# A change to a kernel

A Trainium2 kernel in raw Bass. Each change is traced through the code before it is run; then its result is given, and at the end why.

## The inputs

The reference program's inputs, by name, type and shape:

~~~text
x: float32 [6250, 96]
src: int32 [206250]
dst: int32 [206250]
edge_attr_32: float32 [206250, 32]
edge_attr_4: float32 [206250, 4]
L0_gnn_We: float32 [32, 96]
L0_gnn_be: float32 [96]
L0_gnn_W1: float32 [96, 96]
L0_gnn_b1: float32 [96]
L0_gnn_W2: float32 [96, 96]
L0_gnn_b2: float32 [96]
L0_gnn_gamma: float32 [96]
L0_gnn_beta: float32 [96]
L1_gnn_W_node: float32 [96, 96]
L1_gnn_b_node: float32 [96]
L1_gnn_g_node: float32 [96]
L1_gnn_beta_node: float32 [96]
L1_gnn_W_edge: float32 [4, 96]
L1_gnn_b_edge: float32 [96]
L1_gnn_g_edge: float32 [96]
L1_gnn_beta_edge: float32 [96]
L1_gnn_W_msg: float32 [288, 96]
L1_gnn_b_msg: float32 [96]
L1_gnn_g_msg: float32 [96]
L1_gnn_beta_msg: float32 [96]
~~~

## The kernel

This version passes the check below. Parts that the changes do not touch are left out, as marked.

~~~python
from contextlib import ExitStack
import concourse.bass as bass
from concourse import mybir
N = 6250
E = 206250
F = 96
D0 = 32
D1 = 4
P = 128
EPS = 1e-5
GROUP = 4
MACRO = GROUP * P
TILES = -(-E // P)
MACROS = -(-TILES // GROUP)
SLOTS = 3
UNROLL = 2 * SLOTS
ROUNDS = (MACROS - 1) // UNROLL
UNIT = SLOTS * MACRO
EPAD = -(-MACROS // SLOTS) * UNIT
PARTS = 3
SPLIT = (D1 + 1) * EPAD // P // 2
WINDOW = P - F - 1
NODE_TILES = -(-N // P)
ROWS = (NODE_TILES + 1) * P
# ... lines 25 to 28 left out
COMBINES = -(-NODE_TILES // COMBINE)
FEATURED = NODE_TILES - 1
COMBINED = FEATURED + COMBINES
# ... lines 32 to 35 left out
def build(nc, x, x_t, src_tiles, dst_tiles, dst_first, dst_row, ea32_blocks, ea4_rows,
# ... lines 37 to 39 left out
    ds = bass.ds
    u_table = nc.dram_tensor("u_table", [ROWS, F], fp32, kind="Internal").ap()
    v_table = nc.dram_tensor("v_table", [ROWS, F], fp32, kind="Internal").ap()
    ea4_parts = nc.dram_tensor("ea4_parts", [PARTS * (D1 + 1), EPAD], bf16, kind="Internal").ap()
    sum_table = [nc.dram_tensor(f"sum_table{n}", [ROWS, F + 1], fp32, kind="Internal").ap() for n in range(2)]
    ctx = ExitStack()
    with ctx:
        def sb(name, shape, dt=fp32):
            return ctx.enter_context(nc.sbuf_tensor(name, shape, dt))
        def sem(name):
            return ctx.enter_context(nc.semaphore(name))
# ... lines 51 to 57 left out
        work_b = wide_room[:, 0:ROWS]
        work_a = wide_room[:, ROWS:2 * ROWS]
# ... lines 60 to 68 left out
        ea4 = [sb(f"ea4_{s}", [PARTS * PARTS * (D1 + 1), UNIT], bf16) for s in range(2)]
        dst_b = [sb(f"dst_b{s}", [P, max(UNIT, TILES)], i32) for s in range(2)]
# ... lines 71 to 74 left out
        ea32 = [sb(f"ea32_{s}", [D0 + 1, MACRO]) for s in range(SLOTS)]
        edge_in = [sb(f"edge_in{s}", [P, MACRO]) for s in range(2)]
        edge_w = [sb(f"edge_w{s}", [P, F]) for s in range(SLOTS)]
        window = slice(F, F + WINDOW)
        we_s = sb("we_s", [D0 + 1, F])
        w1_s = sb("w1_s", [F, F])
        w2_s = sb("w2_s", [F, F])
# ... lines 82 to 87 stand in the diff
        wmsg_s = sb("wmsg_s", [F, 3, F])
        bmsg_s = sb("bmsg_s", [1, F])
# ... lines 90 to 104 left out
        before = sb("before", [P, P])
# ... lines 106 to 108 left out
        part = sb("part", [P, 1])
# ... lines 110 to 140 left out
        bank = [ctx.enter_context(nc.psum_tensor(f"bank{i}", [P, 512], fp32)) for i in range(8)]
# ... lines 142 to 144 left out
        eh_ps = [bank[6 + s] for s in range(2)]
        loaded_idx = sem("loaded_idx")
# ... lines 147 to 152 stand in the diff
        dve_step = sem("dve_step")
        first_ready = sem("first_ready")
        first_spread = sem("first_spread")
        window_counted = sem("window_counted")
        window_total = sem("window_total")
        flag_ready = sem("flag_ready")
        attr_in = [sem(f"attr_in{k}") for k in range(2)]
        part_ready = [sem(f"part_ready{k}") for k in range(2)]
        rest_ready = [sem(f"rest_ready{k}") for k in range(2)]
        parts_stored = sem("parts_stored")
        wedge_part = sem("wedge_part")
        wedge_ready = sem("wedge_ready")
        class Layer:
            def __init__(self, n):
# ... lines 167 to 169 left out
                self.ea4_in = [s(f"ea4_in{h}") for h in range(2)]
                self.onehot_ready = s("onehot_ready")
                self.edge_mm = s("edge_mm")
# ... lines 173 to 256 left out
        out_stored = [sem(f"out_stored{s}") for s in range(2)]
        z_bf = z[:, :].bitcast(bf16)
# ... lines 259 to 269 stand in the diff
                with eng.Fori(first, end) as q:
# ... lines 271 to 280 stand in the diff
        AHEAD = 3
        LAG = 2
        NODE_STEP = 2
        def past(m, k):
            return not (isinstance(m, int) and m < k)
# ... lines 286 to 289 left out
        def unit_of(q, h):
            return h // SLOTS % 2, q + (h // UNROLL + 1), h % SLOTS
        block = ctx.enter_context(nc.Block())
        @block.sync
        def _(sp):
            def load_sources(n, m, u):
                sp.dma_start(src_in[u][:, :], src_tiles[:, ds(m * GROUP, SLOTS * GROUP)]).then_inc(L[n].src_in[u], 16)
            def load_x():
                sp.dma_start(z[0:F, 0:N], x_t).then_inc(loaded_x, 16)
            def load_ea32(m, c):
                sp.dma_start(ea32[c][:, :], ea32_blocks[ds(m, 1), :, :].rearrange("a d e -> (a d) e")
# ... lines 301 to 303 left out
            attr = ea4_rows.rearrange("d e -> (d e)").rearrange("(p k c) -> p k c", p=P, k=2)
            for k, work in enumerate((work_a, work_b)):
# ... lines 306 to 311 stand in the diff
                           (bmsg_s, b_msg), (vec, node_vectors)):
                sp.dma_start(to[:, :], of).then_inc(loaded_w, 16)
            sp.dma_start(wmsg_s[:, :, :], w_msg.rearrange("(k p) f -> p k f", p=F)).then_inc(loaded_w, 16)
# ... lines 315 to 326 stand in the diff
                    u = h // SLOTS % 2
                    if past(m, UNROLL):
                        sp.wait_ge(s.pre_ready, m - SLOTS)
                    if past(m, UNROLL):
# ... lines 331 to 339 stand in the diff
                            sp.sem_inc(may_load, 1)
                        sp.dma_start(dst_b[u][window, 0:UNIT], dst_row[:, ds(m * MACRO, UNIT)].to_broadcast([WINDOW, UNIT])
                                     ).then_inc(s.dst_in[u], 16)
                def step(m, q, h, node_work):
# ... lines 344 to 346 left out
                    if past(m, SLOTS):
                        sp.wait_ge(s.pre_mm, m - (SLOTS - 1))
                        sp.sem_inc(may_load, 1)
# ... lines 350 to 363 stand in the diff
                    sp.wait_ge(s.src_in[u], 16)
# ... lines 365 to 370 stand in the diff
                             work_b[:, 0:ROWS // P * (F + 1)]).then_inc(s.g_cleared, 16)
                sp.wait_ge(s.g_cleared, 16)
                if n == 0:
                    def load_ea4(m):
                        for i in range(PARTS):
                            rows = slice(i * PARTS * (D1 + 1), (i + 1) * PARTS * (D1 + 1))
                            sp.dma_start(ea4[0][rows, 0:MACRO], ea4_parts[:, ds(m * MACRO, MACRO)]).then_inc(s.ea4_in[0], 16)
                    load_ea4(0)
                    with sp.Fori(1, MACROS) as m:
                        sp.wait_ge(s.edge_mm, m)
                        load_ea4(m)
                    sp.wait_ge(s.edge_mm, MACROS)
                with sp.Fori(0, MACROS) as m:
                    for g in range(GROUP):
                        sp.dma_start(g_src[:, :], src_tiles[:, ds(m * GROUP + g, 1)], allow_slow_non_contiguous=True).then_inc(s.g_in, 16)
                        sp.dma_start(g_dst[:, :], dst_tiles[:, ds(m * GROUP + g, 1)], allow_slow_non_contiguous=True).then_inc(s.g_in, 16)
                        sp.dma_start(g_row[:, :], dst_row[:, ds(m * MACRO + g * P, P)].to_broadcast([P, P])
                                     ).then_inc(s.g_in, 16)
                        if n == 0:
                            sp.dma_start(ea32[0][:, 0:P], ea32_blocks[ds(m, 1), :, g * P:(g + 1) * P]
                                         .rearrange("a d e -> (a d) e")).then_inc(s.g_in, 16)
                        else:
                            for i in range(PARTS):
                                rows = slice(i * PARTS * (D1 + 1), (i + 1) * PARTS * (D1 + 1))
                                sp.dma_start(ea4[0][rows, 0:P], ea4_parts[:, ds(m * MACRO + g * P, P)]).then_inc(s.g_in, 16)
# ... lines 396 to 414 left out
            for k, pairs in enumerate(STORES):
                t0, t1 = 2 * sum(STORES[:k]), 2 * sum(STORES[:k + 1])
                sp.wait_ge(rows_ready, t1 // 2)
                for work, table, stored in ((work_b, u_table, u_stored), (work_a, v_table, v_stored)):
                    sp.dma_start(table[t0 * P:t1 * P, :].rearrange("(t p) f -> p t f", p=P),
                                 work[:, t0 * F:t1 * F].rearrange("p (t f) -> p t f", f=F)).then_inc(stored, 16)
# ... lines 421 to 436 left out
        def _(pool):
# ... lines 438 to 455 left out
            def fast(n, table):
                s = L[n]
                def step(m, q, h, node_work):
                    u, filled, place = unit_of(q, h)
                    c = h % SLOTS
                    pool.wait_ge(s.src_in[u], filled * 16)
# ... lines 462 to 503 left out
            with pool.Else():
# ... lines 505 to 510 stand in the diff
                    act.wait_ge(s.edge_mm, m + 1)
                    if n == 1:
                        if past(m, 2):
                            act.wait_ge(s.pre_mm, m - 1)
                        nc.scalar.activation(edge_in[e][0:F, :], eh_ps[e][0:F, :], ACT.Relu).then_inc(s.edge_relu, 1)
                    else:
                        nc.scalar.activation(edge_in[e][0:F, :], eh_ps[e][0:F, :], ACT.Relu,
                                             accum_out=edge_sums[:, 0, ds(m, 1)]).then_inc(s.edge_relu, 1)
                        act.wait_ge(s.edge_relu, m + 1)
                        nc.scalar.activation(edge_in[e][0:F, :], edge_in[e][0:F, :], ACT.Square,
                                             accum_out=edge_sums[:, 1, ds(m, 1)]).then_inc(s.edge_sq, 1)
                def step(m, q, h, node_work):
# ... lines 523 to 526 left out
                    if past(m, SLOTS):
                        act.wait_ge(s.seg_mm, m - (SLOTS - 1))
                    nc.scalar.activation(msg[c][:, :, 0:F], gath[c][:, :, :], ACT.Relu).then_inc(s.msg_ready, 1)
                    if n == 1:
                        act.wait_ge(s.msg_ready, m + 1)
                        if past(m, SLOTS):
# ... lines 533 to 535 left out
                    if node_work == "features":
# ... lines 537 to 540 left out
                if n == 1:
                    act.wait_ge(v_stored, 16 * len(STORES))
# ... lines 543 to 549 stand in the diff
                nc.scalar.activation(z_tile[:, :], z[0:F, ds(t * P, P)], ACT.Copy).then_inc(z_tile_ready, 1)
            def node_features(t, done):
                act.wait_ge(nf_pre_ready, done + 1)
                nc.scalar.activation(work_a[:, ds(t * F, F)], nf_pre[:, :], ACT.Relu).then_inc(nf_relu, 1)
# ... lines 554 to 556 left out
                nc.scalar.activation(nf_sq[:, :], work_a[:, ds(t * F, F)], ACT.Square).then_inc(nf_squared, 1)
            def node_scale():
                act.wait_ge(nf_var, 1)
                nc.scalar.activation(st[:, 19:20], st[:, 18:19], ACT.Sqrt, bias=eps_s[0:F, :]).then_inc(nf_sd, 1)
            def general(n):
                s = L[n]
                if n == 1:
# ... lines 564 to 566 left out
                    with act.Fori(0, FEATURED) as t:
                        node_tile(t, t + 1)
# ... lines 569 to 574 stand in the diff
                                             accum_out=edge_sums[:, 0, ds(m, 1)]).then_inc(s.edge_relu, 1)
                        act.wait_ge(s.edge_relu, m + 1)
                        nc.scalar.activation(edge_in[0][0:F, :], edge_in[0][0:F, :], ACT.Square,
                                             accum_out=edge_sums[:, 1, ds(m, 1)]).then_inc(s.edge_sq, 1)
                with act.Fori(0, TILES) as t:
                    if n == 1:
                        act.wait_ge(s.edge_mm, t + 1)
                        nc.scalar.activation(edge_in[0][0:F, 0:P], eh_ps[0][0:F, 0:P], ACT.Relu).then_inc(s.edge_relu, 1)
                    act.wait_ge(s.pre_ready, t + 1)
                    nc.scalar.activation(msg[0][:, 0, 0:F], gath[0][:, 0, :], ACT.Relu).then_inc(s.msg_ready, 1)
# ... lines 585 to 599 stand in the diff
                fast(0)
# ... lines 601 to 607 stand in the diff
                o, w = CHUNKS[c]
                act.wait_ge(w2_mm, c + 1)
                nc.scalar.activation(work_a[0:F, o:o + w], bank[4 + c % 2][0:F, 0:w], ACT.Identity,
                                     bias=vec[:, B2:B2 + 1]).then_inc(h2_ready, 1)
            for c, (o, w) in enumerate(CHUNKS):
                act.wait_ge(w1_mm, c + 1)
                nc.scalar.activation(work_b[0:F, o:o + w], bank[c % 2][0:F, 0:w], ACT.Relu,
# ... lines 615 to 622 left out
            def batch_normed(c):
                o, w = CHUNKS[c]
                nc.scalar.activation(work_a[0:F, o:o + w], work_a[0:F, o:o + w], ACT.Relu, scale=st[:, 5:6],
                                     bias=st[:, 6:7]).then_inc(y_ready, 1)
            def normed(k):
                act.wait_ge(zscale_ready, k + 1)
                for t in (2 * k, 2 * k + 1):
                    rows = wide_room[:, t * F:(t + 1) * F]
# ... lines 631 to 664 left out
            for k, (t0, nt) in enumerate(FIN):
# ... lines 666 to 673 left out
        def _(dve):
            chain = [0]
            def link(ins):
# ... lines 677 to 682 stand in the diff
            nc.vector.memset(sq_sum[:, :, :], 0.0).then_inc(L[1].sq_added, 1)
            nc.vector.memset(nf_sums[:, :, :], 0.0).then_inc(nf_added, 2)
# ... lines 685 to 687 left out
            link(nc.vector.tensor_scalar(part_w[:, :], part[:, :], float(F), None, ALU.subtract))
            dve.wait_ge(first_spread, 1)
            link(nc.vector.tensor_copy(first_all[:, :], bank[0][:, 0:MACROS]))
            link(nc.vector.tensor_tensor(rel[:, :].rearrange("p (m g) -> p m g", g=GROUP),
                                         dst_i[:, 0:TILES].rearrange("p (m g) -> p m g", g=GROUP),
                                         first_all[:, :].unsqueeze(2).to_broadcast([P, MACROS, GROUP]), ALU.subtract))
            above, inside = (dst_b[k][:, 0:TILES].bitcast(fp32) for k in range(2))
            link(nc.vector.tensor_scalar(above, rel[:, :], 0.0, None, ALU.is_ge))
            nc.vector.scalar_tensor_tensor(inside, rel[:, :], float(WINDOW), above, ALU.is_lt,
                                           ALU.mult, accum_out=in_window[:, :]).then_inc(window_counted, 1)
            dve.wait_ge(window_total, 1)
# ... lines 699 to 730 stand in the diff
            def fast(n):
                s = L[n]
                height = F + 1 if n == 0 else F
                def add_sums(m, c):
                    dve.wait_ge(s.seg_mm, m + 1)
                    base = dve.value_load(first_i[0:1, ds(m, 1)], min_val=0, max_val=N - 1)
                    dve.wait_ge(s.acc_added, m + 2)
                    at = acc[0:height, ds(base, WINDOW)]
                    nc.vector.tensor_tensor(at, at, seg_ps[c][0:height, :], ALU.add).then_inc(s.acc_added, 1)
                    if n == 1:
                        dve.wait_ge(s.msg_sq_ready, m + 1)
                        dve.wait_ge(s.sq_added, m + 1)
                        if is_last(m):
                            nc.vector.tensor_tensor(sq_sum[0:TAIL, GROUP - 1, :], sq_sum[0:TAIL, GROUP - 1, :],
                                                    msg_sq[c][0:TAIL, GROUP - 1, :], ALU.add).then_inc(s.sq_added, 1)
                            whole = slice(0, GROUP - 1)
                        else:
                            whole = slice(0, GROUP)
                        nc.vector.tensor_tensor(sq_sum[:, whole, :], sq_sum[:, whole, :], msg_sq[c][:, whole, :],
                                                ALU.add).then_inc(s.sq_added, 1)
                def turned_onehot(m, q, h):
                    u, filled, place = unit_of(q, h)
                    dve.wait_ge(s.dst_in[u], filled * 16)
                    if past(m, 2):
                        dve.wait_ge(s.pre_mm, m - 1)
                    nc.vector.tensor_scalar(edge_in[h % 2][window, :], dst_b[u][window, place * MACRO:(place + 1) * MACRO],
                                            first_all[window, ds(m, 1)], part_w[window, :], ALU.subtract, ALU.is_equal
                                            ).then_inc(s.onehot_t_ready, 1)
                def step(m, q, h, node_work):
                    c = h % SLOTS
                    if past(m, SLOTS):
                        dve.wait_ge(s.seg_mm, m - (SLOTS - 1))
                    nc.vector.tensor_tensor(
                        onehot[c][:, :, :], rel[:, ds(m * GROUP, GROUP)].unsqueeze(2).to_broadcast([P, GROUP, WINDOW]),
                        cols[:, :].unsqueeze(1).to_broadcast([P, GROUP, WINDOW]), ALU.is_equal).then_inc(s.onehot_ready, 1)
# ... lines 766 to 768 left out
                    if node_work == "features" and h == NODE_STEP:
                        node_pre(q, q + 1, pre_bank[c][:, GROUP * F:(GROUP + 1) * F])
                    dve.wait_ge(s.gathered[c], slot_uses(q, h) * (16 * GROUP))
                    nc.vector.tensor_tensor(gath[c][:, :, :], gath[c][:, :, :], pre_ps[c], ALU.add).then_inc(s.pre_ready, 1)
                    if past(m, 1):
                        add_sums(m - 1, (h - 1) % SLOTS)
                    if h == NODE_STEP + 1:
                        if node_work == "features":
                            node_sums(q, q + 1)
                        elif node_work == "combine":
                            combine(q - FEATURED)
# ... lines 780 to 786 stand in the diff
                if n == 0:
                    dve.wait_ge(s.edge_sq, MACROS)
# ... lines 789 to 792 left out
                for c in range(SLOTS):
                    uses = 2 * ROUNDS + (c == 0)
                    if n == 0:
                        dve.wait_ge(s.ea32_in[c], 16 * uses)
                    else:
                        dve.wait_ge(s.v_in[c], 16 * uses)
# ... lines 799 to 805 stand in the diff
            def node_pre(t, done, ps):
                dve.wait_ge(nf_relu, done)
                nc.vector.scalar_tensor_tensor(nf_pre[:, :], ps, rstd[:, ds(t, 1)], b_nodes[:, :], ALU.mult, ALU.add
                                               ).then_inc(nf_pre_ready, 1)
            def node_sums(t, done, rows=P):
                dve.wait_ge(nf_squared, done + 1)
                dve.wait_ge(nf_added, done * 2 + 2)
                nc.vector.tensor_tensor(nf_sums[0:rows, 0, :], nf_sums[0:rows, 0, :], work_a[0:rows, ds(t * F, F)], ALU.add
                                        ).then_inc(nf_added, 1)
                nc.vector.tensor_tensor(nf_sums[0:rows, 1, :], nf_sums[0:rows, 1, :], nf_sq[0:rows, :], ALU.add
                                        ).then_inc(nf_added, 1)
            def short_tile():
                dve.wait_ge(nf_mm, 1)
                nc.vector.scalar_tensor_tensor(nf_pre[:, :], bank[6][:, 0:F], rstd[:, NODE_TILES - 1:NODE_TILES],
                                               b_nodes[:, :], ALU.mult, ALU.add).then_inc(nf_pre_ready, 1)
                node_sums(NODE_TILES - 1, 0, rows_of(NODE_TILES - 1))
            def node_scale():
                dve.wait_ge(nf_total, 1)
                link(nc.vector.tensor_copy(st[:, 0:2], bank[0][0:F, 0:2]))
                link(nc.vector.tensor_scalar(st[:, 10:12], st[:, 0:2], 1.0 / N, None, ALU.mult))
                link(nc.vector.tensor_tensor(st[:, 17:18], st[:, 10:11], st[:, 10:11], ALU.mult))
                nc.vector.tensor_tensor(st[:, 18:19], st[:, 11:12], st[:, 17:18], ALU.subtract).then_inc(nf_var, 1)
# ... lines 828 to 838 left out
            def combine(i):
                at = ds(i * (COMBINE * F), COMBINE * F)
                nf = work_a[:, at].rearrange("p (t f) -> p t f", f=F)
                x1_at = x1[:, at].rearrange("p (t f) -> p t f", f=F)
                per_feature = lambda k: nf_scale[:, k, :].unsqueeze(1).to_broadcast([P, COMBINE, F])
                nc.vector.tensor_tensor(nf, nf, per_feature(0), ALU.mult).then_inc(combined, 1)
                nc.vector.tensor_tensor(x1_at, x1_at, per_feature(1), ALU.add).then_inc(combined, 1)
                dve.wait_ge(combined, i * 3 + 2)
                nc.vector.tensor_tensor(x1_at, x1_at, nf, ALU.add).then_inc(combined, 1)
            def general(n):
                s = L[n]
                if n == 1:
                    short_tile()
                    with dve.Fori(0, FEATURED) as t:
# ... lines 853 to 855 left out
                    node_scale()
# ... lines 857 to 862 stand in the diff
                STEPS = 7
                with dve.Fori(0, TILES) as t:
# ... lines 865 to 869 left out
                    then(2, nc.vector.tensor_scalar(g_same[:, :], g_row[:, :], g_dst_f[:, :], None, ALU.is_equal))
                    then(3, nc.vector.tensor_tensor(g_tmp[:, :], g_same[:, :], before[:, :], ALU.mult))
                    then(4, nc.vector.tensor_reduce(g_dup[:, :], g_tmp[:, :], AX.X, ALU.add))
                    then(5, nc.vector.tensor_scalar(g_isfirst[:, :], g_dup[:, :], 0.0, None, ALU.is_equal))
                    then(6, nc.vector.tensor_tensor(g_diff[:, :], g_dst_f[:, :], dump[:, :], ALU.subtract))
                    then(7, nc.vector.scalar_tensor_tensor(g_to_f[:, :], g_diff[:, :], g_isfirst[:, :], dump[:, :],
                                                           ALU.mult, ALU.add))
                    nc.vector.tensor_copy(g_to[:, :], g_to_f[:, :]).then_inc(s.g_selected, 1)
                    nc.vector.tensor_scalar(g_valid[:, :], g_dst_f[:, :], float(N), None, ALU.is_lt).then_inc(s.g_selected, 1)
                    dve.wait_ge(s.pre_mm, t + 1)
                    dve.wait_ge(s.g_got, (t + 1) * 32)
                    if n == 1:
                        dve.wait_ge(s.g_got_v, (t + 1) * 16)
                        nc.vector.tensor_tensor(g_v[:, :], g_v[:, :], pre_ps[0][:, 0, :], ALU.add).then_inc(s.onehot_ready, 1)
                        dve.wait_ge(s.onehot_ready, t + 1)
                        nc.vector.tensor_tensor(gath[0][:, 0, :], gath[0][:, 0, :], g_v[:, :], ALU.add).then_inc(s.pre_ready, 1)
                        dve.wait_ge(s.msg_sq_ready, t + 1)
                        dve.wait_ge(s.sq_added, t + 1)
                        nc.vector.scalar_tensor_tensor(sq_sum[:, 0, :], msg_sq[0][:, 0, :], g_valid[:, :],
                                                       sq_sum[:, 0, :], ALU.mult, ALU.add).then_inc(s.sq_added, 1)
                    else:
                        nc.vector.tensor_tensor(gath[0][:, 0, :], gath[0][:, 0, :], pre_ps[0][:, 0, :], ALU.add
                                                ).then_inc(s.pre_ready, 1)
                    dve.wait_ge(s.g_sum, t + 1)
                    nc.vector.tensor_tensor(g_new[:, :], g_cur[:, :], bank[3][:, 0:F + 1], ALU.add).then_inc(s.g_new, 1)
                height = F + 1 if n == 0 else F
                for i in range(ROWS // P):
                    dve.wait_ge(s.g_turned, i + 1)
                    nodes = acc[0:height, i * P:(i + 1) * P]
                    nc.vector.tensor_tensor(nodes, nodes, bank[i % 2][0:height, 0:P], ALU.add).then_inc(s.g_stored, 1)
# ... lines 900 to 904 left out
                if n == 0:
                    dve.wait_ge(s.ea4_in[0], 16 * PARTS * MACROS)
                    dve.wait_ge(s.edge_sq, MACROS)
# ... lines 908 to 917 stand in the diff
            link(nc.vector.tensor_reduce(st[:, 9:10], edge_sums[:, 1, :], AX.X, ALU.add))
            link(nc.vector.tensor_scalar(st[:, 10:12], st[:, 8:10], 1.0 / E, None, ALU.mult))
            link(nc.vector.tensor_tensor(st[:, 12:13], st[:, 10:11], st[:, 10:11], ALU.mult))
            nc.vector.tensor_tensor(st[:, 13:14], st[:, 11:12], st[:, 12:13], ALU.subtract).then_inc(evar_ready, 1)
            dve.wait_ge(esd_ready, 1)
            link(nc.vector.reciprocal(st[:, 15:16], st[:, 14:15]))
            link(nc.vector.tensor_tensor(st[:, 16:17], st[:, 15:16], vec[:, GEDGE:GEDGE + 1], ALU.mult))
            for c in range(SLOTS):
                link(nc.vector.tensor_scalar(edge_w[c][0:F, :], wmsg_s[:, 2, :], st[:, 16:17], None, ALU.mult))
            link(nc.vector.tensor_tensor(st[:, 27:28], st[:, 10:11], st[:, 16:17], ALU.mult))
            link(nc.vector.tensor_tensor(edge_shift[:, :], vec[:, BETEDGE:BETEDGE + 1], st[:, 27:28], ALU.subtract))
            nc.vector.tensor_copy(wide[:, 0, :], vec[:, BNODE:BNODE + 1].to_broadcast([F, P])).then_inc(wide_ready, 1)
            for c, (o, w) in enumerate(CHUNKS):
# ... lines 931 to 935 left out
                last = nc.vector.bn_stats(h2_stats[:, c, :], work_a[0:F, o:o + w])
# ... lines 937 to 943 left out
            nc.vector.tensor_tensor(st[:, 6:7], vec[:, BET0:BET0 + 1], st[:, 0:1], ALU.subtract).then_inc(bn0_ready, 1)
            dve.wait_ge(loaded_x, 16)
            def residual(c):
                o, w = CHUNKS[c]
                at = work_a[0:F, o:o + w]
                if c % 2 == 0:
                    dve.wait_ge(y_ready, c // 2 + 1)
                    nc.vector.tensor_tensor(z[0:F, o:o + w], at, z[0:F, o:o + w], ALU.add).then_inc(z_ready, 1)
# ... lines 952 to 976 left out
            before_branch = chain[0]
# ... lines 978 to 991 left out
            nc.vector.scalar_tensor_tensor(st[:, 25:26], st[:, 21:22], 1.0 / E, st[:, 24:25],
                                           ALU.mult, ALU.subtract).then_inc(fvar_ready, 1)
# ... lines 994 to 998 left out
            nc.vector.scalar_tensor_tensor(scale_m[:, F:F + 1], st[:, 23:24], st[:, 29:30], vec[:, BETMSG:BETMSG + 1],
                                           ALU.mult, ALU.add).then_inc(scales_ready, 1)
            dve.wait_ge(mats_mm, 1)
            nc.vector.tensor_copy(mat_m[:, :], bank[1][0:F + 1, 0:F]).then_inc(mats_ready, 1)
            def final_scales(k):
# ... lines 1004 to 1007 left out
                nc.vector.scalar_tensor_tensor(shift[:, t], mv[:, t, 0], -1.0, rstd[:, t], ALU.mult, ALU.mult
                                               ).then_inc(fin_scale, 1)
            for k, (t0, nt) in enumerate(FIN):
                at = x1[:, t0 * F:(t0 + nt) * F]
                dve.wait_ge(fin_mm, k + 1)
                link(nc.vector.tensor_tensor(at, at, bank[2 + k % 4][:, 0:nt * F], ALU.add))
# ... lines 1014 to 1024 left out
        def _(pe):
            pe.wait_ge(pool_const, 6)
            pe.wait_ge(first_ready, 1)
# ... lines 1028 to 1035 stand in the diff
            nc.tensor.matmul(bank[2][0:F, 2 * F:3 * F], centre[:, :], wn_s[:, :], start=True, stop=True).then_inc(centred_mm, 1)
            pe.wait_ge(centred_ready, 1)
            def fast(n):
                s = L[n]
                height = F + 1 if n == 0 else F
                def segments(m, c):
                    pe.wait_ge(s.msg_ready, m + 1)
                    pe.wait_ge(s.onehot_ready, m + 1)
                    if past(m, SLOTS):
                        pe.wait_ge(s.acc_added, m - (SLOTS - 2))
                    for g in range(GROUP):
                        mm = nc.tensor.matmul(seg_ps[c][0:height, :], msg[c][:, g, 0:height], onehot[c][:, g, :],
                                              start=(g == 0), stop=(g == GROUP - 1))
# ... lines 1049 to 1058 stand in the diff
                    if past(m, SLOTS):
                        pe.wait_ge(s.pre_ready, m - (SLOTS - 1))
# ... lines 1061 to 1066 left out
                    if node_work == "features" and h == NODE_STEP:
                        node_matmul(q + 1, pre_bank[c][:, GROUP * F:(GROUP + 1) * F])
                    for g in range(GROUP):
                        tile = slice(g * P, (g + 1) * P)
# ... lines 1071 to 1077 left out
                    if past(m, 1):
                        segments(m - 1, (h - 1) % SLOTS)
                if n == 1:
# ... lines 1081 to 1087 stand in the diff
                return nc.tensor.matmul(to, z_tile[:, :], cn_s[:, :], start=True, stop=True)
            def node_scale(in_loop=True):
                pe.wait_ge(nf_added, 2 * (NODE_TILES + 1))
                if in_loop:
                    pe.wait_ge(L[1].pre_ready, FEATURED * UNROLL - (SLOTS - 1))
# ... lines 1093 to 1100 left out
            def general(n):
                s = L[n]
                if n == 1:
                    node_matmul(0, bank[6][:, 0:F]).then_inc(nf_mm, 1)
                    with pe.Fori(0, FEATURED) as t:
                        pe.wait_ge(nf_pre_ready, t + 1)
                        node_matmul(t + 1, bank[6][:, 0:F]).then_inc(nf_mm, 1)
                    node_scale(False)
                if n == 0:
                    def edge_features(m):
# ... lines 1111 to 1116 stand in the diff
                        edge_features(m)
                with pe.Fori(0, TILES) as t:
# ... lines 1119 to 1122 left out
                    else:
                        nc.tensor.matmul(eh_ps[0][0:F, 0:P], wedge_s[:, :], ea4[0][:, 0:P], start=True, stop=True
                                         ).then_inc(s.edge_mm, 1)
# ... lines 1126 to 1197 left out
def kernel(**inputs):
# ... lines 1199 to 1207 left out
    def rows(v):
# ... lines 1209 to 1240 left out
~~~

## The check

Each version is built for the chip and then run in the instruction-level simulator with its race detector on. The run must end, and the outputs must be finite and agree with the reference within bounds. A version can fail by a data race, a semaphore race, a deadlock, NaN or inf, wrong values, a read of memory that it has not written, or a refusal by the build. The simulator fills memory that was never written with NaN and refuses most reads of bytes that still belong to an earlier tile. The race detector takes semaphore waits and drains, with what follows from them, as order. Queue order serves between TensorE's matmuls and transposes, except in the row-tile case below; on another engine it does not order a compute instruction's write after an earlier compute instruction's read, whatever the distance. It also counts as data races, when nothing orders them, two engines on one PSUM bank and 32-partition quadrant, reads included; two matmuls from different row tiles of one tiling mode into one bank and quadrant; and two Pool instructions in which different Q7 cores both read or both write the same 16 partitions, the cores being counted from each operand's start partition. A wait on an engine's compute instruction covers its earlier compute instructions. Most reads of SBUF or PSUM bytes last written under another tensor's name are refused, padding included.

## Change 1, to the kernel above

~~~diff
--- before.py
+++ after.py
@@ -82,6 +82,7 @@
         wn_s = sb("wn_s", [F, F])
         KE = PARTS * PARTS * (D1 + 1)
         wedge_f = sb("wedge_f", [KE, F])
+        wedge_s32 = sb("wedge_s32", [D1 + 1, F])
         wedge_p = [sb(f"wedge_p{i}", [KE, F], bf16) for i in range(PARTS)]
         wedge_s = sb("wedge_s", [KE, F], bf16)
         third = sb("third", [KE, PARTS])
@@ -147,6 +148,7 @@
         loaded_w = sem("loaded_w")
         loaded_wedge = sem("loaded_wedge")
         edge_row = sem("edge_row")
+        ea4_first = [sem(f"ea4_first{u}") for u in range(2)]
         loaded_acc = sem("loaded_acc")
         loaded_x = sem("loaded_x")
         pool_const = sem("pool_const")
@@ -259,11 +261,15 @@
         a_bf, b_bf = work_a[:, :].bitcast(bf16), work_b[:, :].bitcast(bf16)
         split_parts = [[a_bf[:, 2 * SPLIT:3 * SPLIT], z_bf[:, 0:SPLIT], z_bf[:, SPLIT:2 * SPLIT]],
                        [b_bf[:, 2 * SPLIT:3 * SPLIT], z_bf[:, 2 * SPLIT:3 * SPLIT], a_bf[:, 0:SPLIT]]]
+        attr_parts = ea4_parts.rearrange("(i d) e -> i (d e)", i=PARTS).rearrange("i (p k c) -> i p k c", p=P, k=2)
+        ea4_32 = [dst_b[u][0:D1 + 1, 0:UNIT].bitcast(fp32) for u in range(2)]
         FIN = [(i, min(GROUP, NODE_TILES - i)) for i in range(0, NODE_TILES, GROUP)]
         rows_of = lambda i: min(P, N - i * P)
-        def sweep(eng, step, spans):
+        def sweep(eng, step, spans, after_peeled=None):
             for h in range(UNROLL):
                 step(h, 0, h, spans[0][2])
+                if after_peeled is not None:
+                    after_peeled(h)
             for first, end, node_work, before_it in spans:
                 if before_it is not None:
                     before_it()
@@ -271,10 +277,10 @@
                     for h in range(UNROLL):
                         step(q * UNROLL + h, q, h, node_work)
             step(MACROS - 1, ROUNDS, 0, None)
-        def spans_of(n, before_combining=None):
+        def spans_of(n, before=(None, None)):
             if n == 0:
-                return [(1, ROUNDS, None, None)]
-            return [(1, FEATURED, "features", None), (FEATURED, COMBINED, "combine", before_combining),
+                return [(1, 2, None, before[0]), (2, ROUNDS, None, before[1])]
+            return [(1, FEATURED, "features", None), (FEATURED, COMBINED, "combine", before[1]),
                     (COMBINED, ROUNDS, None, None)]
         ZW_BANKS = 8
         ACT_AHEAD = 4
@@ -306,6 +312,7 @@
                 sp.dma_start(work[:, 0:SPLIT], attr[:, k, :]).then_inc(attr_in[k], 16)
             for u in range(2):
                 load_sources(0, u * SLOTS, u)
+            sp.dma_start(wedge_s32[:, :], w_edge_b).then_inc(loaded_w, 16)
             for i in range(PARTS * PARTS):
                 sp.dma_start(wedge_f[i * (D1 + 1):(i + 1) * (D1 + 1), :], w_edge_b).then_inc(loaded_wedge, 16)
             for to, of in ((we_s, we_b), (w1_s, w1), (w2_s, w2), (wn_s, w_node),
@@ -315,12 +322,9 @@
             for c in range(SLOTS):
                 load_ea32(c, c)
             sp.dma_start(acc[0:F, 0:N], x_t).then_inc(loaded_acc, 16)
-            attr_parts = ea4_parts.rearrange("(i d) e -> i (d e)", i=PARTS).rearrange("i (p k c) -> i p k c", p=P, k=2)
-            for k in range(2):
-                for i in range(PARTS):
-                    sp.wait_ge(part_ready[k], i + 1)
-                    sp.dma_start(attr_parts[i, :, k, :], split_parts[k][i]).then_inc(parts_stored, 16)
-            sp.wait_ge(parts_stored, 16 * 2 * PARTS)
+            sp.wait_ge(window_counted, 1)
+            for u in range(2):
+                sp.dma_start(ea4_32[u], ea4_rows[:, u * UNIT:(u + 1) * UNIT]).then_inc(ea4_first[u], 16)
             def fast(n):
                 s = L[n]
                 def load_unit(m, q, h):
@@ -331,9 +335,10 @@
                         load_sources(n, m, u)
                     if past(m, UNROLL):
                         sp.wait_ge(s.edge_mm, m - SLOTS)
-                    for i in range(PARTS):
-                        rows = slice(i * PARTS * (D1 + 1), (i + 1) * PARTS * (D1 + 1))
-                        sp.dma_start(ea4[u][rows, :], ea4_parts[:, ds(m * MACRO, UNIT)]).then_inc(s.ea4_in[u], 16)
+                    if n == 1 or past(m, UNROLL):
+                        for i in range(PARTS):
+                            rows = slice(i * PARTS * (D1 + 1), (i + 1) * PARTS * (D1 + 1))
+                            sp.dma_start(ea4[u][rows, :], ea4_parts[:, ds(m * MACRO, UNIT)]).then_inc(s.ea4_in[u], 16)
                     if n == 1:
                         if past(m, UNROLL):
                             sp.wait_ge(s.onehot_t_ready, m - SLOTS)
@@ -350,14 +355,14 @@
                     if n == 0:
                         if past(m, SLOTS):
                             load_ea32(m, c)
-                        if not past(m, SLOTS + 1) and c == 0 and past(m, 1):
-                            load_x()
                     else:
                         base = sp.value_load(first_i[0:1, ds(m, 1)], min_val=0, max_val=N - 1)
                         if not past(m, 1):
                             sp.wait_ge(v_stored, 16 * len(STORES))
                         sp.dma_start(edge_w[c][window, :], v_table[ds(base, WINDOW), :]).then_inc(s.v_in[c], 16)
-                sweep(sp, step, spans_of(n))
+                def parts_there():
+                    sp.wait_ge(parts_stored, 16 * 2 * PARTS)
+                sweep(sp, step, spans_of(n, (parts_there, load_x)) if n == 0 else spans_of(n))
             def general(n):
                 s = L[n]
                 for u in range(2):
@@ -365,6 +370,9 @@
                 if n == 0:
                     for c in range(SLOTS):
                         sp.wait_ge(s.ea32_in[c], 16)
+                    for u in range(2):
+                        sp.wait_ge(ea4_first[u], 16)
+                    sp.wait_ge(parts_stored, 16 * 2 * PARTS)
                     load_x()
                 sp.wait_ge(s.g_zero, 1)
                 sp.dma_start(sum_table[n].rearrange("(p t) f -> p (t f)", p=P),
@@ -505,6 +513,20 @@
                 general(1, u_table)
         @block.scalar
         def _(act):
+            def attribute_part(k, i):
+                if i == 0:
+                    act.wait_ge(attr_in[k], 16)
+                else:
+                    act.wait_ge(rest_ready[k], i)
+                if i == PARTS - 1 and k == 1:
+                    act.wait_ge(part_ready[0], PARTS)
+                work = (work_a, work_b)[k]
+                nc.scalar.activation(split_parts[k][i], work[:, 0:SPLIT], ACT.Copy).then_inc(part_ready[k], 1)
+                act.wait_ge(part_ready[k], i + 1)
+                nc.scalar.dma_start(attr_parts[i, :, k, :], split_parts[k][i]).then_inc(parts_stored, 16)
+            def later_parts(h):
+                if h < 2 * (PARTS - 1):
+                    attribute_part(h % 2, h // 2 + 1)
             def fast(n):
                 s = L[n]
                 def edge_features(m, e):
@@ -543,7 +565,8 @@
                     node_tile(NODE_TILES - 1, 0)
                     node_features(NODE_TILES - 1, 0)
                 edge_features(0, 0)
-                sweep(act, step, spans_of(n, node_scale))
+                sweep(act, step, spans_of(n, (None, node_scale if n == 1 else None)),
+                      (lambda h: later_parts(h)) if n == 0 else None)
             def node_tile(t, done):
                 if not isinstance(done, int) or done:
                     act.wait_ge(nf_pre_ready, done)
@@ -569,6 +592,8 @@
                         node_features(t, t + 1)
                     node_scale()
                 if n == 0:
+                    for h in range(UNROLL):
+                        later_parts(h)
                     with act.Fori(0, MACROS) as m:
                         act.wait_ge(s.edge_mm, m + 1)
                         nc.scalar.activation(edge_in[0][0:F, :], eh_ps[0][0:F, :], ACT.Relu,
@@ -585,15 +610,8 @@
                     if n == 1:
                         act.wait_ge(s.msg_ready, t + 1)
                         nc.scalar.activation(msg_sq[0][:, 0, :], msg[0][:, 0, 0:F], ACT.Square).then_inc(s.msg_sq_ready, 1)
-            for i in range(PARTS):
-                for k, work in enumerate((work_a, work_b)):
-                    if i == 0:
-                        act.wait_ge(attr_in[k], 16)
-                    else:
-                        act.wait_ge(rest_ready[k], i)
-                    if i == PARTS - 1 and k == 1:
-                        act.wait_ge(part_ready[0], PARTS)
-                    nc.scalar.activation(split_parts[k][i], work[:, 0:SPLIT], ACT.Copy).then_inc(part_ready[k], 1)
+            attribute_part(0, 0)
+            attribute_part(1, 0)
             act.wait_ge(flag_ready, 1)
             ordered = act.value_load(flag_i[0:1, 0:1], min_val=0, max_val=1)
             with act.If(ordered == 1):
@@ -601,7 +619,7 @@
             with act.Else():
                 general(0)
             act.wait_ge(L[0].swept, 1)
-            act.wait_ge(loaded_w, 16 * 7)
+            act.wait_ge(loaded_w, 16 * 8)
             act.wait_ge(evar_ready, 1)
             nc.scalar.activation(st[:, 14:15], st[:, 13:14], ACT.Sqrt, bias=eps_s[0:F, :]).then_inc(esd_ready, 1)
             def mlp_out(c):
@@ -677,6 +695,32 @@
                 chain[0] += 1
                 ins.then_inc(dve_step, 1)
                 dve.wait_ge(dve_step, chain[0])
+            def attribute_rest(k, i):
+                work = (work_a, work_b)[k]
+                dve.wait_ge(part_ready[k], i + 1)
+                nc.vector.tensor_tensor(work[:, 0:SPLIT], work[:, 0:SPLIT], split_parts[k][i], ALU.subtract
+                                        ).then_inc(rest_ready[k], 1)
+            def edge_weight_parts():
+                dve.wait_ge(loaded_wedge, 16 * PARTS * PARTS)
+                for i in range(PARTS):
+                    link(nc.vector.tensor_copy(wedge_p[i][:, :], wedge_f[:, :]))
+                    if i < PARTS - 1:
+                        link(nc.vector.tensor_tensor(wedge_f[:, :], wedge_f[:, :], wedge_p[i][:, :], ALU.subtract))
+                rows = PARTS * (D1 + 1)
+                link(nc.vector.tensor_scalar(third[:, 0:1], part[0:KE, :], float(rows), None, ALU.is_lt))
+                link(nc.vector.tensor_scalar(third[:, 2:3], part[0:KE, :], float(2 * rows), None, ALU.is_ge))
+                link(nc.vector.tensor_tensor(third[:, 1:2], third[:, 0:1], third[:, 2:3], ALU.add))
+                link(nc.vector.tensor_scalar(third[:, 1:2], third[:, 1:2], 0.0, None, ALU.is_equal))
+                link(nc.vector.tensor_scalar(wedge_s[:, :], wedge_p[0][:, :], third[:, 0:1], None, ALU.mult))
+                link(nc.vector.scalar_tensor_tensor(wedge_s[:, :], wedge_p[1][:, :], third[:, 1:2], wedge_s[:, :],
+                                                    ALU.mult, ALU.add))
+                nc.vector.scalar_tensor_tensor(wedge_s[:, :], wedge_p[2][:, :], third[:, 2:3], wedge_s[:, :],
+                                               ALU.mult, ALU.add).then_inc(wedge_ready, 1)
+            def later_rests(h):
+                if h < 2 * (PARTS - 1) - 1:
+                    attribute_rest((h + 1) % 2, (h + 1) // 2)
+                if h == 2 * (PARTS - 1) - 1:
+                    edge_weight_parts()
             link(nc.vector.memset(eps_s[:, :], EPS))
             for s in range(SLOTS):
                 link(nc.vector.memset(msg[s][:, :, F:F + 1], 1.0))
@@ -699,32 +743,13 @@
             link(nc.vector.tensor_scalar(flag_f[:, :], bank[1][0:1, 0:1], float(TILES * P), None, ALU.is_equal))
             dve.wait_ge(window_counted, 1)
             nc.vector.tensor_copy(flag_i[:, :], flag_f[:, :]).then_inc(flag_ready, 1)
-            for i in range(PARTS - 1):
-                for k, work in enumerate((work_a, work_b)):
-                    dve.wait_ge(part_ready[k], i + 1)
-                    nc.vector.tensor_tensor(work[:, 0:SPLIT], work[:, 0:SPLIT], split_parts[k][i], ALU.subtract
-                                            ).then_inc(rest_ready[k], 1)
-            dve.wait_ge(loaded_wedge, 16 * PARTS * PARTS)
-            for i in range(PARTS):
-                link(nc.vector.tensor_copy(wedge_p[i][:, :], wedge_f[:, :]))
-                if i < PARTS - 1:
-                    link(nc.vector.tensor_tensor(wedge_f[:, :], wedge_f[:, :], wedge_p[i][:, :], ALU.subtract))
-            rows = PARTS * (D1 + 1)
-            link(nc.vector.tensor_scalar(third[:, 0:1], part[0:KE, :], float(rows), None, ALU.is_lt))
-            link(nc.vector.tensor_scalar(third[:, 2:3], part[0:KE, :], float(2 * rows), None, ALU.is_ge))
-            link(nc.vector.tensor_tensor(third[:, 1:2], third[:, 0:1], third[:, 2:3], ALU.add))
-            link(nc.vector.tensor_scalar(third[:, 1:2], third[:, 1:2], 0.0, None, ALU.is_equal))
-            link(nc.vector.tensor_scalar(wedge_s[:, :], wedge_p[0][:, :], third[:, 0:1], None, ALU.mult))
-            link(nc.vector.scalar_tensor_tensor(wedge_s[:, :], wedge_p[1][:, :], third[:, 1:2], wedge_s[:, :],
-                                                ALU.mult, ALU.add))
-            nc.vector.scalar_tensor_tensor(wedge_s[:, :], wedge_p[2][:, :], third[:, 2:3], wedge_s[:, :],
-                                           ALU.mult, ALU.add).then_inc(wedge_ready, 1)
             nc.vector.tensor_scalar(centre[:, :], ident[0:F, 0:F], 1.0 / F, None, ALU.subtract).then_inc(centre_ready, 1)
             dve.wait_ge(centre_ready, 1)
             link(nc.vector.tensor_copy(zw_s[:, 2 * F:3 * F], centre[:, :]))
             dve.wait_ge(centred_mm, 1)
             link(nc.vector.tensor_copy(zw_s[:, 0:2 * F], bank[2][0:F, 0:2 * F]))
             nc.vector.tensor_copy(cn_s[:, :], bank[2][0:F, 2 * F:3 * F]).then_inc(centred_ready, 1)
+            attribute_rest(0, 0)
             dve.wait_ge(loaded_acc, 16)
             dve.wait_ge(flag_ready, 1)
             ordered = dve.value_load(flag_i[0:1, 0:1], min_val=0, max_val=1)
@@ -780,7 +805,7 @@
                 if n == 1:
                     short_tile()
                     turned_onehot(0, 0, 0)
-                sweep(dve, step, spans_of(n, node_scale))
+                sweep(dve, step, spans_of(n, (None, node_scale if n == 1 else None)), later_rests if n == 0 else None)
                 add_sums(MACROS - 1, 0)
                 dve.wait_ge(s.edge_relu, MACROS)
                 dve.wait_ge(s.msg_ready, MACROS)
@@ -799,7 +824,7 @@
                 for u in range(2):
                     fills = ROUNDS + (u == 0)
                     dve.wait_ge(s.src_in[u], 16 * fills)
-                    dve.wait_ge(s.ea4_in[u], 16 * PARTS * fills)
+                    dve.wait_ge(s.ea4_in[u], 16 * PARTS * (fills - 1 if n == 0 else fills))
                     if n == 1:
                         dve.wait_ge(s.dst_in[u], 16 * fills)
                 dve.wait_ge(s.acc_added, MACROS + 2)
@@ -857,6 +882,10 @@
                     with dve.Fori(0, COMBINES) as i:
                         combine(i)
                     dve.wait_ge(u_stored, 16 * len(STORES))
+                else:
+                    for h in range(UNROLL):
+                        later_rests(h)
+                    dve.wait_ge(parts_stored, 16 * 2 * PARTS)
                 dve.wait_ge(s.acc_added, 2)
                 nc.vector.memset(work_b[:, :], 0.0).then_inc(s.g_zero, 1)
                 own = sem(f"g_dve_{n}")
@@ -908,10 +937,13 @@
                 else:
                     dve.wait_ge(s.edge_relu, TILES)
                     dve.wait_ge(s.sq_added, TILES + 1)
+            before_branch = chain[0]
             with dve.If(ordered == 1):
                 fast(0)
+            after_branch, chain[0] = chain[0], before_branch
             with dve.Else():
                 general(0)
+            assert chain[0] == after_branch
             nc.vector.memset(st[:, :], 0.0).then_inc(L[0].swept, 1)
             dve.wait_ge(L[0].swept, 1)
             link(nc.vector.tensor_reduce(st[:, 8:9], edge_sums[:, 0, :], AX.X, ALU.add))
@@ -1028,8 +1060,7 @@
             nc.tensor.matmul(bank[0][:, 0:MACROS], ones[0:1, :], first_f[:, :], start=True, stop=True).then_inc(first_spread, 1)
             pe.wait_ge(window_counted, 1)
             nc.tensor.matmul(bank[1][0:1, 0:1], in_window[:, :], ones[:, 0:1], start=True, stop=True).then_inc(window_total, 1)
-            pe.wait_ge(loaded_w, 16 * 7)
-            pe.wait_ge(wedge_ready, 1)
+            pe.wait_ge(loaded_w, 16 * 8)
             pe.wait_ge(centre_ready, 1)
             nc.tensor.matmul(bank[2][0:F, 0:2 * F], centre[:, :], wmsg_s[:, 0:2, :].rearrange("p k f -> p (k f)"),
                              start=True, stop=True)
@@ -1049,10 +1080,20 @@
                     mm.then_inc(s.seg_mm, 1)
                 def edge_features(m, q, h):
                     u, filled, place = unit_of(q, h)
-                    pe.wait_ge(s.ea4_in[u], filled * (16 * PARTS))
                     if past(m, 2):
                         pe.wait_ge(s.edge_relu, m - 1)
-                    nc.tensor.matmul(eh_ps[h % 2][0:F, :], wedge_s[:, :], ea4[u][:, place * MACRO:(place + 1) * MACRO],
+                    macro = slice(place * MACRO, (place + 1) * MACRO)
+                    if n == 0 and not past(m, UNROLL):
+                        pe.wait_ge(ea4_first[u], 16)
+                        nc.tensor.matmul(eh_ps[h % 2][0:F, :], wedge_s32[:, :], ea4_32[u][:, macro],
+                                         start=True, stop=True).then_inc(s.edge_mm, 1)
+                        return
+                    if n == 0:
+                        if not past(m, UNROLL + 1):
+                            pe.wait_ge(wedge_ready, 1)
+                        filled = filled - 1
+                    pe.wait_ge(s.ea4_in[u], filled * (16 * PARTS))
+                    nc.tensor.matmul(eh_ps[h % 2][0:F, :], wedge_s[:, :], ea4[u][:, macro],
                                      start=True, stop=True).then_inc(s.edge_mm, 1)
                 def step(m, q, h, node_work):
                     c = h % SLOTS
@@ -1081,7 +1122,7 @@
                     node_matmul(0, bank[6][:, 0:F]).then_inc(nf_mm, 1)
                     pe.wait_ge(nf_pre_ready, 1)
                 edge_features(0, 0, 0)
-                sweep(pe, step, spans_of(n, node_scale))
+                sweep(pe, step, spans_of(n, (None, node_scale if n == 1 else None)))
                 segments(MACROS - 1, 0)
             def node_matmul(done, to):
                 pe.wait_ge(z_tile_ready, done + 1)
@@ -1111,6 +1152,7 @@
                         pe.wait_ge(s.ea4_in[0], (m + 1) * (16 * PARTS))
                         nc.tensor.matmul(eh_ps[0][0:F, :], wedge_s[:, :], ea4[0][:, 0:MACRO], start=True, stop=True
                                          ).then_inc(s.edge_mm, 1)
+                    pe.wait_ge(wedge_ready, 1)
                     edge_features(0)
                     with pe.Fori(1, MACROS) as m:
                         pe.wait_ge(s.edge_sq, m)
~~~

### Trace

1. Hunks in diff order.
   - New `wedge_s32` [5,96] fp32; new semaphores `ea4_first[0..1]`.
   - `attr_parts` moves up; `ea4_32[u]` is an fp32 view of `dst_b[u][0:5, 0:1536]`. `sweep` gains `after_peeled`; `spans_of(0)` becomes (1,2) and (2,67), each with an action before it.
   - SP: a DMA into `wedge_s32` on `loaded_w`; the six part stores go; two DMAs fill `ea4_32` after `window_counted`.
   - `load_unit` skips `ea4` for the first two units of layer 0; `load_x` moves behind the span q=1; `parts_there` waits 96 before it. `general` gains waits.
   - ACT: `attribute_part` writes a part and issues its store; (0,0) and (1,0) run before the branch, the rest after peeled steps. `loaded_w` becomes 16*8.
   - : `attribute_rest`, but for (0,0), which stays before the branch, and `edge_weight_parts` move into the peeled steps; the `ea4_in` count drops by one fill; chain bookkeeping surrounds the branch.
   - PE: the early `wedge_ready` wait goes; macros 0..5 use fp32 operands; a `wedge_ready` wait stands before macro 6 and in `general`.

2. Constants: TILES=1612, MACROS=403, ROUNDS=67, UNIT=1536, EPAD=207360, SPLIT=4050. Macros 0..5 are peeled, 6..401 are looped, and 402 is the last.

3. `loaded_w`: `we_s, w1_s, w2_s, wn_s, bmsg_s, vec` and `wmsg_s` make 7 DMAs, and `wedge_s32` makes 8. Both printed waits read 16*8=128, the full total, so no partial count can satisfy them. PE passes 128 before it reads `wedge_s32`. Its source `w_edge_b` already fills five-row slices of `wedge_f`, so the shape fits.

4. Are the `dst_b` bytes free when `ea4_32` is filled? `above` and `inside` live there; the `scalar_tensor_tensor` that writes `inside` and reads `above` increments `window_counted`, and SP waits for 1. The DMA then writes rows 0..4 under the tensor's own name. Layer 1 writes only partitions 96..126 of `dst_b`. Width is max(1536,1612)=1612 elements of four bytes, so 1536 fp32 columns fit. SP's new wait comes after the loads printed ahead of it, and `flag_ready` itself needs the same DVE point, so it adds no cycle on the printed lines.

5. PE on macros 0..5. `unit_of(0,h)` gives u=0 for 0..2 and u=1 for 3..5, places 0..2; column u*1536+place*512 equals m*512, so macro m reads its own attributes. `ea4_first[u]` >= 16 is one DMA's full count. Both operands are fp32 starting at partition 0 with K=5, and output is 96 by 512 fp32, one bank, as the Trainium skill's PSUM page limits it. `edge_relu >= m-1` still guards the bank's reuse.

6. PE on macro 6: step(5) reaches `edge_features(6,0,6)`, assuming the one-ahead pattern that the call `edge_features(0, 0, 0)` before the sweep implies. `not past(6, 7)` holds, so `wedge_ready` is waited. filled = 2-1 = 1, so `ea4_in[0] >= 48`. In q=1, macro 7 has u=0, filled 1. Macro 402 comes from q=66, h=6: filled 68-1=67, and the loads of u=0 at 6,12,...,402 number 67. The DVE tail waits for fills-1, that is 67 and 66. These counts agree.

7. Could SP read `ea4_parts` for macro 6 before it is stored? No `load_unit` call stands between the definition of `step` and `sweep(sp, ...)`, so `load_unit` is called from `step` itself without lookahead. Unit 6 therefore belongs to q=1, and `parts_there` waits 96 = 6 stores * 16 just before it. That closes the DRAM read.

8. Split chain, run by hand.
   - Before the branch: ACT writes (0,0), (1,0); DVE does rest(0,0).
   - After DVE h=0: rest(1,0) needs `part_ready[1]>=1`, there. After ACT h=0: part(0,1) needs `rest_ready[0]>=1`, there.
   - DVE h=1: rest(0,1) needs `part_ready[0]>=2`, from ACT h=0. ACT h=1: part(1,1) needs `rest_ready[1]>=1`.
   - DVE h=2: rest(1,1) needs `part_ready[1]>=2`, from ACT h=1. ACT h=2: part(0,2) needs `rest_ready[0]>=2`.
   - DVE h=3: weight parts. ACT h=3: part(1,2) needs `rest_ready[1]>=2` and `part_ready[0]>=3`.

9. Does this cross with the pipeline? ACT step 0 needs `pre_ready>=1`, which DVE step 0 gives, and edge_mm 2, for which PE needs no part. DVE step 1 needs segments(0), which need ACT's message 0, given in ACT step 0. ACT step 1 needs `pre_ready>=2`, issued before DVE blocks at h=2. PE blocks on `wedge_ready` only in step 5; DVE step 3 needs seg_mm 3, from PE step 3. SP blocks after its peeled steps, on ACT h=3 alone. No cycle results.

10. Overlaps. Part (1,2) lies in `a_bf[0:4050]`, over `work_a[:,0:2025]`; `part_ready[0]>=3` and `rest_ready[0]>=2` end every use of those bytes. The (0,0) store reads `a_bf[8100:12150]`, elsewhere. Each store is issued after `part_ready[k] >= i+1`. `load_x` overwrites `z`: SP has waited all six stores, and each later part waited the DVE subtraction that read the earlier one, so readers of `z_bf` are ordered too.

11. Later writers of `work_a` and `work_b`, but for the memset of `work_b` in `general`, follow `L[0].swept`. In `fast`, DVE waits `ea4_in`, whose loads SP issued after 96 in `parts_stored`; in `general`, DVE waits `parts_stored` before the memset of `work_b`.

12. What went with the removed PE wait? It covered DVE's read of `bank[1]` for `flag_f`. `centre_ready` is incremented after that instruction and is still waited, and `centred_ready` covers `bank[2]`. ACT and DVE still wait `flag_ready`, which covers the earlier DVE setup.

13. `chain`: both branches call `later_rests` for h 0..5, hence `edge_weight_parts` once each, and no other printed layer-0 line in the branches links. `chain[0]` is reset for the Else, so the `dve_step` values match in either branch, and the assert holds on printed lines.

14. Layer 1 with the new `spans_of`: `before[1]` carries `node_scale` for PE, ACT and DVE, and SP passes nothing, as before. Calls with one argument remain legal.

15. Growth is 384 bytes per partition and two semaphores, small on both counts.

16. The riskiest new access is the read of `ea4_parts` for macro 6 after stores issued from ACT; `sp.wait_ge(parts_stored, 16 * 2 * PARTS)` before q=1 closes it. The remaining doubt lies in omitted lines that might use `dst_b`, the work rooms or `loaded_w`. The forecast is that the version passes.

Verdict before the run: it passes the check (chance of passing: 78 in 100).

### Result

The version passed the check.

## Why change 1 passed

A near version failed with a semaphore race:

~~~text
SemaphoreRace: PE (I-6011) waits for semaphore $104 ea4_first >= 16, which can be met by SP (I-80) (incremented it to 16) and also by SP (I-81) (incremented it to 32): on hardware the wait may pass after either.
~~~

From that version to this one:

~~~diff
--- before.py
+++ after.py
@@ -149,5 +149,5 @@
         loaded_wedge = sem("loaded_wedge")
         edge_row = sem("edge_row")
-        ea4_first = sem("ea4_first")
+        ea4_first = [sem(f"ea4_first{u}") for u in range(2)]
         loaded_acc = sem("loaded_acc")
         loaded_x = sem("loaded_x")
@@ -325,5 +325,5 @@
             sp.wait_ge(window_counted, 1)
             for u in range(2):
-                sp.dma_start(ea4_32[u], ea4_rows[:, u * UNIT:(u + 1) * UNIT]).then_inc(ea4_first, 16)
+                sp.dma_start(ea4_32[u], ea4_rows[:, u * UNIT:(u + 1) * UNIT]).then_inc(ea4_first[u], 16)
             def fast(n):
                 s = L[n]
@@ -371,5 +371,6 @@
                     for c in range(SLOTS):
                         sp.wait_ge(s.ea32_in[c], 16)
-                    sp.wait_ge(ea4_first, 32)
+                    for u in range(2):
+                        sp.wait_ge(ea4_first[u], 16)
                     sp.wait_ge(parts_stored, 16 * 2 * PARTS)
                     load_x()
@@ -1084,5 +1085,5 @@
                     macro = slice(place * MACRO, (place + 1) * MACRO)
                     if n == 0 and not past(m, UNROLL):
-                        pe.wait_ge(ea4_first, (u + 1) * 16)
+                        pe.wait_ge(ea4_first[u], 16)
                         nc.tensor.matmul(eh_ps[h % 2][0:F, :], wedge_s32[:, :], ea4_32[u][:, macro],
                                          start=True, stop=True).then_inc(s.edge_mm, 1)
~~~

The easiest place to break was the arrival of the first fp32 attributes. SP issues two DMAs back to back, one per unit, with no wait between them: `sp.dma_start(ea4_32[u], ea4_rows[:, u * UNIT:(u + 1) * UNIT]).then_inc(ea4_first[u], 16)`. PE must start macros 0 to 2 when the first has landed and macros 3 to 5 when the second has.

The near version gave both DMAs one semaphore, and PE waited `pe.wait_ge(ea4_first, (u + 1) * 16)`. For u=0 that is 16 out of a total of 32. The message states the rule: the wait "can be met by SP (I-80)" and "also by SP (I-81)". The Trainium skill's DMA page gives the mechanism: a DMA's increment of 16 is made up of separate engine completions, and those of the second DMA can fill the count before all of the first has landed.

Here `ea4_first = [sem(f"ea4_first{u}") for u in range(2)]` gives each DMA its own count. `pe.wait_ge(ea4_first[u], 16)` is then the full total of one DMA. The earlier contents of `dst_b` are finished at `sp.wait_ge(window_counted, 1)`, and the later bf16 loads of layer 0 follow `sp.wait_ge(parts_stored, 16 * 2 * PARTS)`.

On a chip. No chip run of this version is shown, and a pass in the simulator leaves that open.

The trace in hindsight. The forecast was right. Step 5 decided it: `ea4_first[u]` >= 16 "is one DMA's full count", the property that the near version lacks. The counts of 128 in step 3, 67 and 66 in step 6 and 96 in step 7 recount correctly.



Steps 6, 7 and 9 lean on left-out lines: the PE step's call for macro m+1, the place where SP's step calls `load_unit`, and part of the ACT step. The pass supports the assumed order for the checked run, and settles the doubt in step 16 about hidden uses of `dst_b`, the work rooms or `loaded_w` there. The near version's message names PE's wait on `ea4_first`, which PE has only in `fast`, so the `ordered == 1` side ran there; the other side is likely not run.

To carry over. When a change issues several DMAs with no wait between them and a consumer waits for each one separately, check that each has its own semaphore, or that each increment which a wait on a shared one does not count is ordered after that wait or after the increments that it counts.
